# A change to a kernel

A Trainium2 kernel in raw Bass. Each change is traced through the code before it is run; then its result is given, and at the end why.

## The inputs

From the reference program:

~~~python
kernel_name = 'mk_flamingo_gated_d1_seqx_r4_825e32'
~~~

The reference program's inputs, by name, type and shape:

~~~text
x: float32 [4, 512, 512]
ctx_1024: float32 [4, 512, 256]
g_xattn: float32 [1]
g_ffn: float32 [1]
L0_xattn_Wq: float32 [128, 256]
L0_xattn_bq: float32 [128]
L0_xattn_Wk: float32 [128, 256]
L0_xattn_bk: float32 [128]
L0_ffn_W_up: float32 [2048, 512]
L0_ffn_W_gate: float32 [2048, 512]
L0_ffn_W_down: float32 [512, 2048]
~~~

## The kernel

This version passes the check below. Parts that the changes do not touch are left out, as marked.

~~~python
from contextlib import ExitStack
import concourse.bass as bass
from concourse import mybir
def gated_block_kernel(nc, x, xT, first, ctxT, wqkT, wugT, wdT, x1_dram, out):
    F32, F16, BF16 = mybir.dt.float32, mybir.dt.float16, mybir.dt.bfloat16
    ALU, ACT, AX = mybir.AluOpType, mybir.ActivationFunctionType, mybir.AxisListType
    P = 128
    NB, ROWS, DM = x.shape
    NC = ctxT.shape[2]
    KD = DM // P
    NT = ROWS // P
    NE = wdT.shape[1]
    WCOLS = NE * KD * P
    NABS = 4
    ACOLS = WCOLS // NABS
    NU = NE // 2
    NN = 2 * NU
    UC = 2 * KD * P
    LN_EPS, Q_EPS = 1e-5, 1e-8
    NWARM = 6
    FW = first.shape[2]
    XS = 2.0 ** 8
    HS = 2.0 ** -5
    MAGIC = 1.5 * 2.0 ** 23
# ... lines 25 to 27 left out
    with stack:
        def sb(name, shape, dt=F32):
            return stack.enter_context(nc.sbuf_tensor(name, shape, dt))
        def sem(name):
            return stack.enter_context(nc.semaphore(name))
# ... lines 33 to 46 left out
        NG = NB * NT
        small = sb("small", [P, 200])
        used = [0]
        def cut(n):
            used[0] += n
            return small[:, used[0] - n:used[0]]
# ... lines 53 to 72 left out
        pair = [stack.enter_context(nc.psum_tensor(f"pair{j}", [P, 1024], F32)) for j in range(4)]
        bank = [pair[j // 2][:, (j % 2) * 512:(j % 2 + 1) * 512] for j in range(8)]
# ... lines 75 to 105 left out
        s_c = {c: sem(f"s_c{c}") for c in ("11", "12", "22")}
        s_silu = {c: sem(f"s_silu{c}") for c in ("11", "12", "21", "22")}
        s_mul = {c: sem(f"s_mul{c}") for c in ("11", "12", "21", "22")}
        s_hi = {c: sem(f"s_hi{c}") for c in ("11", "12", "21", "22")}
        s_lo = {c: sem(f"s_lo{c}") for c in ("11", "12", "21", "22")}
        SUMS = ("S1", "S2", "S3", "S4")
        s_sh = {c: sem(f"s_sh{c}") for c in SUMS}
        s_shi = {c: sem(f"s_shi{c}") for c in SUMS}
        s_slo = {c: sem(f"s_slo{c}") for c in SUMS}
        s_tw, s_fin, s_ef = sem("s_tw"), sem("s_fin"), sem("s_ef")
        s_half = sem("s_half")
        s_dt, s_ev, s_shift = sem("s_dt"), sem("s_ev"), sem("s_shift")
        A11, A12, A21, A22, S1, S2, S4, S3 = range(8)
        T_ORDER = ("B11", "B21", "T3", "T1", "T2", "B22", "T4")
        T_ORDER_B = ("T3", "B11", "B21", "T1", "T2", "B22", "T4")
        PIECES = ("T3",)
        P_OF = {"B11": 1, "B21": 2, "T1": 5, "T2": 6, "B22": 3, "T3": 7, "T4": 4}
        T_BLK = {"B11": 0, "B21": 1, "B22": 2, "T1": 3, "T2": 4, "T3": 5, "T4": 6}
        HSLOT = {"11": 0, "12": 1, "21": 2, "22": 3}
        LAST_D = NN - 4
        FIN = ([(j, t) for j, first in ((1, 0), (1, 2), (6, 0), (5, 0), (7, 0), (2, 0), (3, 0), (4, 0)) for t in (first, first + 1)] +
               [(j, t) for j in (5, 2, 6, 3, 7, 4) for t in (2, 3)])
        OPERAND = {1: "11", 2: "21", 3: "S4", 4: "22", 5: "S1", 6: "S2", 7: "S3"}
        WEIGHT = {1: (0, 0), 2: (1, 0), 3: (1, 1), 4: "T4", 5: "T1", 6: "T2", 7: "T3"}
        TARGET = {1: (0, 0), 2: (0, 0), 3: (0, 1), 4: (1, 0), 5: (1, 1), 6: (0, 1), 7: (1, 1)}
        def t_done(n, blk):
            return T_ORDER.index(blk) + 1 if n < NU else 7 + T_ORDER_B.index(blk) + 1
        def x_tile(b, i):
            return x_sb[:, (b * NT + i) * DM:(b * NT + i + 1) * DM]
        def y_tile(b, i):
            return x_tile(b % 2, i)
        def rows(ap):
            return ap.rearrange("p (h n) -> p h n", h=2)
        def xn_tile(b, i):
            return xf[:, b * NT * DM:(b + 1) * NT * DM].rearrange("p (h n) -> p h n", h=2)[:, :, i * 256:(i + 1) * 256]
        def xf_half(b, h):
            return in_tiles(xf[:, (2 * b + h) * 1024:(2 * b + h + 1) * 1024])
        def in_tiles(block):
            return block.rearrange("p (i n) -> p i n", i=NT)
        def xb_block(lo, blk):
            return (xb_hi, xb_lo)[lo][:, T_BLK[blk] * 1024:(T_BLK[blk] + 1) * 1024]
        def d_tb_done(n, blk):
            return 32 if n < NU else 32 + 2 * NT * 16 if blk in PIECES else 64
        def f16_half(block, h):
            return in_tiles(block.bitcast(F16)[:, h * 1024:(h + 1) * 1024])
# ... lines 151 to 166 left out
        def at_batch(b):
            return at_sb[b % 2].rearrange("p (k m) -> p k m", k=KD)
        def pt_bank(b, i):
            return (ps_pt[0], ps_pt[1], ps_e[0], ps_e[1])[i] if b == 0 else ps_pt[i % 2]
        def e_bank(b, i):
            return (ps_x if b == 0 and i >= 2 else ps_e)[i % 2]
        def p_rows(b, i):
            if b == 0 and i >= 2:
                return at_sb[1][:, (i % 2) * DM:(i % 2 + 1) * DM]
            return p_sb[i % 2]
        def xt_tile(i):
            return xt_flat[:, i * KD * P:(i + 1) * KD * P].rearrange("p (k t) -> p k t", k=KD)
        def w_unit(m, u):
            return w_sb[:, m * WCOLS + u * UC:m * WCOLS + (u + 1) * UC]
        def a_unit(m, u):
            return wbf[:, m, u * 2 * UC:u * 2 * UC + UC]
        def a_blk(u, a):
            return wbf[:, :, u * 2 * UC + a * 256:u * 2 * UC + (a + 1) * 256]
        def h_part(n, c, lo):
            o = (HSLOT[c] + 4 * lo) * 512
            return h_ring[n % 4][:, o:o + 512]
        def sum_f32(c):
            return xf[:, 4096 + SUMS.index(c) * 512:4096 + (SUMS.index(c) + 1) * 512]
        def sum_part(n, c, lo):
            if c == "S1":
                return h_part(n, "12", lo)
            k = ((n - LAST_D) * 3 + SUMS.index(c) - 1) * 2 + lo
            for home, size in ((xt_flat, 8), (xf[:, 6144:8192], 8), (t3_flat, 4), (early, 4)):
                if k < size:
                    return home[:, k * 256:(k + 1) * 256].bitcast(F16)
                k -= size
        def hidden(n, c, lo):
            return h_part(n, c, lo) if c in HSLOT else sum_part(n, c, lo)
        def hidden_ready(n, c):
            return (s_lo[c], n + 1) if c in HSLOT else (s_slo[c], n - LAST_D + 1)
        def last_td(r, c):
            view = t_d[:, 8 * DM:16 * DM].rearrange("p (u r c n) -> p u r c n", u=4, r=2, c=2)
            return view[:, :, r, c, :]
        def last_t(blk):
            m, u = {"T1": (0, 0), "T2": (0, 4), "T3": (1, 0), "T4": (1, 4)}[blk]
            units = wbf[:, m, :].rearrange("p (u c) -> p u c", u=NU)
            return units[:, u:u + 4, A21 * 256:(A21 + 1) * 256]
        def fin_done(j, t):
            return FIN.index((j, t)) + 1
        def fin_bank(j, t):
            return bank[{1: (0, 1, 6, 7), 6: (0, 1, 6, 7), 7: (0, 1, 6, 7), 4: (0, 1, 6, 7),
                         5: (2, 3, 2, 3), 3: (2, 3, 2, 3), 2: (4, 5, 4, 5)}[j][t]][:, 0:256]
        def fin_rows(j, t):
            b, c = TARGET[j]
            return y_tile(b, t)[:, c * 256:(c + 1) * 256]
        def cb(n, c):
            return cbuf[c][n % len(cbuf[c])]
        def d_half_done(n, c):
            return n - 4 - n % 2 + (1 if c in ("12", "22") else 0) + 1
        def hold(eng, s, value):
            eng.wait_ge(s, value)
            eng.nop(nofuse=True)
        block = stack.enter_context(nc.Block())
        @block.sync
        def _(sp):
            def load_ctx(b):
                if b > 1:
                    sp.wait_ge(s_proj, 2 * (b - 1))
                sp.dma_start(ctx_sb, ctxT[b].rearrange("p c r -> p (c r)")).then_inc(d_ctx[b], 16)
            def load_x(b):
                sp.dma_start(x_sb[:, b * NT * DM:(b + 1) * NT * DM].rearrange("p (i n) -> p i n", i=NT),
                             x[b].rearrange("(i p) n -> p i n", p=P)).then_inc(d_x[b], 16)
            def load_xt(b, i):
                if b > 0:
                    sp.wait_ge(s_xm, (b - 1) * NT + i + 1)
                sp.dma_start(xt_tile(i), xT[b, i]).then_inc(d_xt[i], 16)
            def load_ug(m, c):
                sp.dma_start(w_sb[:, m * WCOLS + c * ACOLS:m * WCOLS + (c + 1) * ACOLS],
                             wugT[m][:, c * ACOLS:(c + 1) * ACOLS]).then_inc(d_w[m][c], 16)
            def down_cols(c):
                return wdT.rearrange("p e n -> p (e n)")[:, c * ACOLS:(c + 1) * ACOLS]
            def load_down(c):
                if c >= 2:
                    sp.wait_ge(s_abs, 2 * NABS + c)
                sp.dma_start(xf[:, (2 if c == 0 else 3) * ACOLS:(3 if c == 0 else 4) * ACOLS],
                             down_cols(c)).then_inc(d_w[2][c], 16)
            for c in range(NC):
                sp.dma_start(first_sb[:, c, :], first[:, c, :]).then_inc(d_first[c], 16)
            load_ctx(1)
            sp.dma_start(wqk[:, :, :, :], wqkT).then_inc(d_qk, 16)
# ... lines 252 to 272 left out
            def spill(g):
                sp.wait_ge(s_x1, g + 1)
                sp.dma_start(x1_dram[g // NT - 2, g % NT], x_tile(g // NT, g % NT)).then_inc(d_spill, 16)
            def stage_down(c):
                if c == 0:
                    sp.wait_ge(s_xm, NG)
                elif c == 1:
                    sp.wait_ge(s_td, 4)
                else:
                    sp.wait_ge(s_tda, c - 1)
                sp.dma_start(xt_flat[:, :], down_cols(c)).then_inc(d_dw, 16)
# ... lines 284 to 324 left out
            for blk in ("B11", "B21", "T1", "T2", "B22", "T3", "T4"):
                transpose_block(NU, blk)
            def store(b, i):
                sp.wait_ge(s_ev, 24 + b * NT + i + 1)
                return sp.dma_start(out[b, i * P:(i + 1) * P, :], y_tile(b, i))
            for b in range(2):
                for i in range(NT):
                    store(b, i).then_inc(d_half[b], 16)
                sp.wait_ge(d_half[b], 16 * NT)
                sp.wait_ge(d_spill, 16 * 8)
                sp.dma_start(x_sb[:, b * NT * DM:(b + 1) * NT * DM].rearrange("p (i n) -> p i n", i=NT),
                             x1_dram[b].rearrange("i p n -> p i n")).then_inc(d_re[b], 16)
            for b, t, j in ((2, 0, 3), (2, 1, 3), (3, 0, 4), (3, 1, 4), (2, 2, 3), (2, 3, 3), (3, 2, 4)):
                sp.wait_ge(s_ef, fin_done(j, t))
                sp.dma_start(out[b, t * P:(t + 1) * P, :], y_tile(b, t)).then_inc(d_out, 16)
            for c in (1, 0):
                sp.wait_ge(s_ef, fin_done((4, 7)[c], 3))
                sp.dma_start(out[3, 3 * P:4 * P, c * 256:(c + 1) * 256], y_tile(3, 3)[:, c * 256:(c + 1) * 256])\
                    .then_inc(d_out, 16)
            sp.wait_ge(d_out, 16 * 9)
        @block.gpsimd
        def _(pool):
            pool.memset(ones[:, :], 1.0).then_inc(s_ones, 1)
            pool.memset(ident[:, :], 0.0).then_inc(s_id, 1)
            pool.memset(mhalf, -0.5).then_inc(s_const, 1)
# ... lines 350 to 357 left out
            def step(ins):
                steps[0] += 1
                ins.then_inc(s_pool, 1)
                hold(pool, s_pool, steps[0])
            def coef(ins):
                coefs[0] += 1
                ins.then_inc(s_cf, 1)
                pool.wait_ge(s_cf, coefs[0])
            def rstd1(b, i):
                g = b * NT + i
                hold(pool, s_ln1, g + 1)
                step(pool.tensor_scalar(ve1[:, i:i + 1], mv1[:, i, 1:2], LN_EPS, 1.0, ALU.add, ALU.mult))
                step(pool.tensor_tensor(r1[:, i:i + 1], ve1[:, i:i + 1], mhalf, ALU.pow))
                step(pool.tensor_tensor(tr1[:, i:i + 1], r1[:, i:i + 1], tanh_sb[:, 0:1], ALU.mult))
                pool.tensor_scalar(km1[:, g:g + 1], mv1[:, i, 0:1], tr1[:, i:i + 1], -1.0, ALU.mult, ALU.mult)\
                    .then_inc(s_r1, 1)
            def rstd2(b, i):
                hold(pool, s_ln2, b * NT + i + 1)
                step(pool.tensor_scalar(ve2[:, i:i + 1], mv2[:, i, 1:2], LN_EPS, 1.0 / XS ** 2, ALU.add, ALU.mult))
                pool.tensor_tensor(r2[:, i:i + 1], ve2[:, i:i + 1], mhalf, ALU.pow).then_inc(s_r2, 1)
            def sum_1(u):
                hold(pool, s_tern, u + 1)
                if u == 2:
                    hold(pool, s_half, 1)
                pool.tensor_tensor(a_blk(u, S1), a_blk(u, A21), a_blk(u, A22), ALU.add).then_inc(s_sum, 1)
            def sum_2(u):
                hold(pool, s_sum, 4 * u + 1)
                pool.tensor_tensor(a_blk(u, S2), a_blk(u, S1), a_blk(u, A11), ALU.subtract).then_inc(s_sum, 1)
            def sum_4(u):
                hold(pool, s_sum, 4 * u + 2)
                pool.tensor_tensor(a_blk(u, S4), a_blk(u, A12), a_blk(u, S2), ALU.subtract).then_inc(s_sum, 1)
            def sum_3(u):
                pool.tensor_tensor(a_blk(u, S3), a_blk(u, A11), a_blk(u, A21), ALU.subtract).then_inc(s_sum, 1)
            pool.wait_ge(s_tanh, 1)
            pool.wait_ge(s_const, 4)
            rstd1(0, 0)
            rstd1(0, 1)
            for b in range(NB - 1):
                for i in range(NT):
# ... lines 397 to 401 left out
                    if b == 2 and i == 0:
                        pool.wait_ge(s_red, 2)
                        coef(pool.tensor_scalar(kap0[:, :], scale[:, 0:1], XS / HS, 0.0, ALU.mult, ALU.add))
                        coef(pool.tensor_tensor(kap[:, :], kap0[:, :], mone[:, :], ALU.pow))
                        pool.tensor_scalar(su[:, :], scale[:, 0:1], 1.0 / XS, 0.0, ALU.mult, ALU.add).then_inc(s_coef, 1)
            rstd1(NB - 1, 2)
            sum_1(0)
# ... lines 409 to 429 left out
            hold(pool, s_tl, t_done(NU, "T1"))
            pool.tensor_tensor(xf_half(3, 0), xf_half(3, 1), xf_half(3, 0), ALU.subtract).then_inc(s_t2, 1)
            hold(pool, s_t2, 2)
            pool.tensor_tensor(xf_half(2, 1), xf_half(2, 1), xf_half(3, 0), ALU.subtract).then_inc(s_t4, 1)
            hold(pool, s_tda, 3)
            hold(pool, d_tb["T3"], d_tb_done(NU, "T3"))
            hold(pool, s_sum, 4 * NU)
            pool.tensor_tensor(last_t("T1"), last_td(0, 1), last_td(0, 0), ALU.subtract).then_inc(s_tw, 1)
            pool.tensor_tensor(last_t("T3"), last_td(1, 1), last_td(0, 1), ALU.subtract).then_inc(s_tw, 1)
            hold(pool, s_tw, 1)
            pool.tensor_tensor(last_t("T2"), last_td(1, 1), last_t("T1"), ALU.subtract).then_inc(s_tw, 1)
            hold(pool, s_tw, 3)
            pool.tensor_tensor(last_t("T4"), last_td(1, 0), last_t("T2"), ALU.subtract).then_inc(s_tw, 1)
            def h_of(n, c):
                return cb(n, c)[:, 0:512]
            def low_s(n, c):
                hold(pool, s_shi[c], n - LAST_D + 1)
                pool.tensor_tensor(sum_part(n, c, 1), sum_f32(c), sum_part(n, c, 0), ALU.subtract).then_inc(s_slo[c], 1)
            for k in range(4):
                n = LAST_D + k
                hold(pool, s_mul["12"], n + 1)
                if k > 0:
                    hold(pool, s_slo["S3"], k)
                pool.tensor_tensor(sum_f32("S3"), h_of(n, "11"), h_of(n, "12"), ALU.subtract).then_inc(s_sh["S3"], 1)
                hold(pool, s_mul["22"], n + 1)
                if k > 0:
                    hold(pool, s_slo["S1"], k)
                pool.tensor_tensor(sum_f32("S1"), h_of(n, "12"), h_of(n, "22"), ALU.add).then_inc(s_sh["S1"], 1)
                hold(pool, s_sh["S3"], k + 1)
                if k > 0:
                    hold(pool, s_slo["S2"], k)
                pool.tensor_tensor(sum_f32("S2"), h_of(n, "22"), sum_f32("S3"), ALU.subtract).then_inc(s_sh["S2"], 1)
                low_s(n, "S3")
                hold(pool, s_mul["21"], n + 1)
                hold(pool, s_sh["S2"], k + 1)
                if k > 0:
                    hold(pool, s_slo["S4"], k)
                pool.tensor_tensor(sum_f32("S4"), h_of(n, "21"), sum_f32("S2"), ALU.subtract).then_inc(s_sh["S4"], 1)
                low_s(n, "S4")
        @block.tensor
        def _(pe):
            def project(b, m):
                if m == 0:
                    pe.wait_ge(d_ctx[b], 16)
                for c in range(NC):
                    last = pe.matmul((ps_q, ps_k)[m], wqk[:, c, m, :], ctx_sb[:, c * ROWS:(c + 1) * ROWS],
                                     start=(c == 0), stop=(c == NC - 1))
                last.then_inc(s_proj, 1)
            def energy(b, i):
                if b == 0 and i == 0:
                    pe.wait_ge(s_k0, 2)
                    pe.wait_ge(s_q0, 1)
                elif b == 0 and i == 2:
                    pe.wait_ge(s_qk, 2)
                elif i == 0:
                    pe.wait_ge(s_qk, b * 2 + 2)
                if i >= 2 and b > 0:
                    pe.wait_ge(s_exp, b * NT + i - 1)
                pe.matmul(e_bank(b, i), q_sb[:, i * P:(i + 1) * P], k_sb, start=True, stop=True).then_inc(s_e, 1)
            def transpose_p(b, i):
                if b == 0 and i > 0:
                    pe.wait_ge(s_pn0, i)
                else:
                    pe.wait_ge(s_pn, max(b - 1, 0) * NT + i + 1 + (b > 0))
                if b > 0:
                    pe.wait_ge(s_at, b * NT + i - (i > 0))
                for k in range(KD):
                    cols = slice(k * P, (k + 1) * P)
                    last = pe.transpose(pt_bank(b, i)[:, cols], p_rows(b, i)[:, cols], ident[:, :])
                last.then_inc(s_pt, 1)
            def mix(b, i):
# ... lines 501 to 512 left out
                last.then_inc(s_xm, 1)
            def total(lo, hi, count, at):
                pe.wait_ge(s_abs, count)
                pe.matmul(at[:, 0:hi - lo], ones[:, :], wabs[:, lo:hi], start=True, stop=True).then_inc(s_tot, 1)
            pe.wait_ge(s_ones, 1)
            for _ in range(NWARM):
# ... lines 519 to 580 left out
            def product1(n):
# ... lines 582 to 592 left out
                if n >= 4:
                    pe.wait_ge(s_ev, 4 * min(n - 3, LAST_D))
                product(n, 1, ps_c[n % 2], A11, "B11", True)
            def product2(n):
                if n == 0:
                    pe.wait_ge(s_exp, NG)
                else:
                    pe.wait_ge(s_c["11"], n)
                product(n, 2, ps_y, A12, "B21", True)
            def product5(n):
                if n == 0:
                    pe.wait_ge(s_x1, NG)
                else:
                    pe.wait_ge(s_c["12"], n)
                if n < NU:
                    pe.wait_ge(s_sum, 4 * n + 1)
                product(n, 5, ps_z, S1, "T1", True)
            def product6(n):
                pe.wait_ge(s_cp1, n + 1)
                if n < NU:
                    pe.wait_ge(s_sum, 4 * n + 2)
                product(n, 6, ps_c[n % 2], S2, "T2", False)
            def product3(n):
                pe.wait_ge(s_cp5, n + 1)
                if n < NU:
                    pe.wait_ge(s_sum, 4 * n + 3)
                product(n, 3, ps_z, S4, "B22", False)
            def product7(n):
                pe.wait_ge(s_cu2, n + 1)
                if n < NU:
                    pe.wait_ge(s_sum, 4 * n + 4)
                product(n, 7, ps_c[n % 2], S3, "T3", False)
            def product4(n):
                pe.wait_ge(s_c["22"], n + 1)
                product(n, 4, ps_c[n % 2], A22, "T4", False)
            def expand(dst, units, b, i, first, last, lo_col=0, hi_col=DM):
                for n in units:
                    for r in range(2):
# ... lines 631 to 643 left out
            def down_half(n):
                q, h = (n - 3) // 2, (n - 3) % 2
                for i in range(NT):
                    if i < 2:
                        pe.wait_ge(s_mul["21"], n)
                    else:
                        pe.wait_ge(s_ev, 4 * (n - 3) + i - 1)
                    expand(ps_c[(n - 1) % 2][:, (i % 2) * 512:(i % 2 + 1) * 512], (2 * q, 2 * q + 1), h, i, True, True)
# ... lines 652 to 655 left out
                product6(n)
                product3(n)
                if n >= 3:
                    down_half(n)
                product7(n)
                product1(n + 1)
                product2(n + 1)
                product5(n + 1)
                product4(n)
            n = NN - 1
            ends = (NN - 4, NN - 3, NN - 2)
            def final(j, t, units, first, last):
                for u in units:
                    c = OPERAND[j]
                    ready, count = hidden_ready(u, c)
                    pe.wait_ge(ready, count)
                    w = WEIGHT[j]
                    cols = last_t(w)[:, u - LAST_D, :] if j >= 4 else last_td(*w)[:, u - LAST_D, :]
                    for lo in range(2):
                        ins = pe.matmul(fin_bank(j, t), hidden(u, c, lo)[:, t * P:(t + 1) * P], cols,
                                        start=first and u == units[0] and lo == 0,
                                        stop=last and u == units[-1] and lo == 1, skip_group_check=j in (3, 4, 6, 7))
                if last:
                    ins.then_inc(s_fin, 1)
            product6(n)
            product3(n)
            product7(n)
            pe.wait_ge(s_mul["21"], n)
            pe.wait_ge(s_ev, 4 * LAST_D)
            for t in range(2):
                final(1, t, ends + (n,), True, True)
            product4(n)
            pe.wait_ge(s_tw, 4)
            pe.wait_ge(s_c["11"], NN)
            for t in range(2):
                final(5, t, ends, True, False)
            for t in range(2):
                pe.wait_ge(s_ef, fin_done(1, t))
                final(6, t, ends, False, False)
            pe.wait_ge(s_c["12"], NN)
            for t in range(2):
                final(2, t, ends, True, False)
            pe.wait_ge(s_mul["21"], NN)
            for t in range(2, 4):
                final(1, t, ends + (n,), True, True)
            for t in range(2):
                final(6, t, (n,), False, True)
            for t in range(2):
                final(5, t, (n,), False, True)
            for t in range(2):
                pe.wait_ge(s_ef, fin_done(6, t))
                final(7, t, ends + (n,), False, True)
            for t in range(2):
                final(2, t, (n,), False, True)
            for t in range(2):
                pe.wait_ge(s_ef, fin_done(5, t))
                final(3, t, ends + (n,), False, True)
            for t in range(2):
                pe.wait_ge(s_ef, fin_done(7, t))
                final(4, t, ends + (n,), False, True)
            for t in range(2, 4):
                pe.wait_ge(s_ef, fin_done(3, t - 2))
                final(5, t, ends + (n,), True, True)
            for t in range(2, 4):
                pe.wait_ge(s_ef, fin_done(2, t - 2))
                final(2, t, ends + (n,), True, True)
            for t in range(2, 4):
                pe.wait_ge(s_ef, fin_done(1, t))
                final(6, t, ends + (n,), False, True)
            for t in range(2, 4):
                pe.wait_ge(s_ef, fin_done(5, t))
                final(3, t, ends + (n,), False, True)
            for t in range(2, 4):
                pe.wait_ge(s_ef, fin_done(6, t))
                final(7, t, ends + (n,), False, True)
            for t in range(2, 4):
                pe.wait_ge(s_ef, fin_done(7, t))
                final(4, t, ends + (n,), False, True)
        @block.scalar
        def _(act):
            def sum_abs(m, c):
                act.wait_ge(d_w[m][c], 16)
                if m < 2:
                    src = w_sb[:, m * WCOLS + c * ACOLS:m * WCOLS + (c + 1) * ACOLS]
                else:
                    src = xf[:, (2 if c == 0 else 3) * ACOLS:(3 if c == 0 else 4) * ACOLS]
                k = m * NABS + c
                if 2 <= k < 2 * NABS:
                    act.wait_ge(s_abs, k - 1)
                junk = src if m == 2 else (xb_hi, xb_lo)[k % 2][:, 5 * 1024:7 * 1024]
                act.activation(junk, src, ACT.Abs,
                               accum_out=wabs[:, m * NABS + c:m * NABS + c + 1]).then_inc(s_abs, 1)
            def bias_qk(b, m):
                if m == 0 and b > 0:
                    act.wait_ge(s_e, b * NT)
                act.wait_ge(s_proj, (b - 1) * 2 + m + 1)
                act.activation((q_sb, k_sb)[m], (ps_q, ps_k)[m], ACT.Identity,
                               bias=bqk_sb[:, m:m + 1]).then_inc(s_qk, 1)
            def exp_row(b, i):
                if b > 0:
                    act.wait_ge(s_pt, b * NT + i - 1)
                act.wait_ge(s_max, b * NT + i + 1)
                act.activation(p_rows(b, i), e_bank(b, i), ACT.Exp, bias=nmax[:, i:i + 1],
                               accum_out=zsum[:, i:i + 1]).then_inc(s_exp, 1)
            def norm_p(b, i):
                act.wait_ge(s_rz, b * NT + i + 1)
                act.activation(p_rows(b, i), p_rows(b, i), ACT.Copy, scale=rz[:, i:i + 1]).then_inc(s_pn, 1)
            def copy_at(b, i):
                act.wait_ge(s_pt, b * NT + i + 1)
                act.activation(at_batch(b)[:, :, i * P:(i + 1) * P],
                               pt_bank(b, i).rearrange("p (k m) -> p k m", k=KD), ACT.Copy).then_inc(s_at, 1)
            def round_unit(u):
                act.wait_ge(s_inv, 1)
                for m in range(2):
                    act.activation(w_unit(m, u), w_unit(m, u), ACT.Identity, bias=magic,
                                   scale=inv[:, m:m + 1]).then_inc(s_round, 1)
            def sign_unit(u):
                act.wait_ge(s_round, 2 * u + 2)
                act.activation(wbf[:, :, u * 2 * UC:u * 2 * UC + UC],
                               w_sb[:, :].rearrange("p (m c) -> p m c", m=2)[:, :, u * UC:(u + 1) * UC],
                               ACT.Sign, bias=nmagic).then_inc(s_tern, 1)
            def sign_part(u, m):
                act.wait_ge(s_round, 2 * u + m + 1)
                ins = act.activation(a_unit(m, u), w_unit(m, u), ACT.Sign, bias=nmagic)
                if m == 1:
                    ins.then_inc(s_tern, 1)
                else:
                    ins.then_inc(s_half, 1)
            def high_t(n, blk, src):
                before = ({"B22": "B11", "T3": "B21", "T2": "T3"} if n < NU else
                          {"B22": "B11", "T2": "B11", "T4": "B21"}).get(blk)
                if before:
                    act.wait_ge(d_tb[before], d_tb_done(n, before))
                act.activation(stage(n, blk, 0), src, ACT.Copy).then_inc(s_th, 1)
# ... lines 790 to 880 left out
            def silu(n, c):
                if c == "21":
                    act.wait_ge(s_p[4], n + 1)
                    if n > 0:
                        act.wait_ge(s_lo["21"], n)
                    if n > LAST_D:
                        act.wait_ge(s_sh["S4"], n - LAST_D)
                    src = ps_c[n % 2][:, 0:512]
                else:
                    act.wait_ge(s_c[c], n + 1)
                    src = cb(n, c)[:, 0:512]
                if n == 0:
                    act.wait_ge(s_coef, 1)
                act.activation(cb(n, c)[:, 0:512], src, ACT.Silu, scale=su[:, :]).then_inc(s_silu[c], 1)
            def high_h(n, c):
                act.wait_ge(s_mul[c], n + 1)
                if n >= 4:
                    act.wait_ge(s_dt, 4 * d_half_done(n, c))
                act.activation(h_part(n, c, 0), cb(n, c)[:, 0:512], ACT.Copy).then_inc(s_hi[c], 1)
            def high_s(n, c):
                act.wait_ge(s_sh[c], n - LAST_D + 1)
                if c == "S1":
                    act.wait_ge(s_dt, 4 * d_half_done(n, "12"))
                act.activation(sum_part(n, c, 0), sum_f32(c), ACT.Copy).then_inc(s_shi[c], 1)
            def copy_1(n):
                act.wait_ge(s_p[1], n + 1)
                if n == 0:
                    act.wait_ge(s_tl, t_done(0, "T2"))
                else:
                    act.wait_ge(s_lo["11"], n)
                if n > LAST_D:
                    act.wait_ge(s_sh["S3"], n - LAST_D)
                act.activation(cb(n, "11"), ps_c[n % 2][:, :], ACT.Copy).then_inc(s_cp1, 1)
            def copy_u2(n):
                act.wait_ge(s_p[6], n + 1)
                if n == 0:
                    act.wait_ge(s_tl, t_done(0, "T4"))
                else:
                    act.wait_ge(s_lo["12"], min(n, LAST_D))
                if n > LAST_D:
                    act.wait_ge(s_sh["S1"], n - LAST_D)
                act.activation(cb(n, "12"), ps_c[n % 2][:, :], ACT.Copy).then_inc(s_cu2, 1)
            def copy_5(n):
                act.wait_ge(s_p[5], n + 1)
                if n == 0:
                    act.wait_ge(s_tl, t_done(0, "T1"))
                elif n == 1:
                    act.wait_ge(s_tl, t_done(0, "B22"))
                else:
                    act.wait_ge(s_lo["22"], n - 1)
                if n > LAST_D + 1:
                    act.wait_ge(s_sh["S2"], n - LAST_D - 1)
                act.activation(cb(n, "22"), ps_z[:, :], ACT.Copy).then_inc(s_cp5, 1)
            def shift(b, i):
                act.wait_ge(s_ev, 4 * {0: 2, 1: 5, 2: 8, 3: 9}[b] + i + 1)
                act.activation(y_tile(b, i), y_tile(b, i), ACT.Identity, bias=km1[:, b * NT + i:b * NT + i + 1])\
                    .then_inc(s_shift, 1)
            def round_down(c):
                act.wait_ge(d_dw, 16 * (c + 1))
                act.wait_ge(s_inv, 2)
                act.activation(xt_flat[:, :], xt_flat[:, :], ACT.Identity, bias=magic, scale=inv[:, 2:3])\
                    .then_inc(s_dround, 1)
            def sign_down(c):
                act.wait_ge(s_dround, c)
                act.wait_ge(d_spill, 16 * 8)
                act.wait_ge(s_x2n, NG if c > 1 else 3 * NT)
                act.activation(t_d[:, c * ACOLS:(c + 1) * ACOLS], xt_flat[:, :], ACT.Sign, bias=nmagic).then_inc(s_tda, 1)
# ... lines 948 to 951 left out
            high_t(0, "T4", xf_half(0, 1))
            sign_part(2, 1)
            copy_5(0)
            copy_u2(0)
            silu(0, "11")
            for n in range(NN):
                down = n >= 3
                if n > 0:
                    silu(n - 1, "21")
                    copy_u2(n)
                if n == 7:
                    shift(0, 0)
                if n > LAST_D:
                    high_s(n - 1, "S1")
                    high_s(n - 1, "S2")
                if n > 0:
                    high_h(n - 1, "21")
                high_h(n, "11")
                if n == 7:
                    shift(0, 1)
                silu(n, "12")
                if n == 0:
                    round_unit(3)
                if n == 1:
                    sign_unit(3)
                if n == 3:
                    round_unit(4)
                    sign_unit(4)
                if n == 4:
                    round_unit(5)
# ... lines 982 to 1040 left out
        def _(dve):
            def row_max(b, i):
                dve.wait_ge(s_e, b * NT + i + 1)
                dve.tensor_reduce(nmax[:, i:i + 1], e_bank(b, i), AX.X, ALU.max, negate=True).then_inc(s_max, 1)
            def row_rsum(b, i):
                hold(dve, s_exp, b * NT + i + 1)
                dve.reciprocal(rz[:, i:i + 1], zsum[:, i:i + 1]).then_inc(s_rz, 1)
            marks = [0]
            def stats1(b, i):
                if i == 0:
                    hold(dve, d_x[b], 16)
                dve.bn_stats(st1[:, i, :], x_tile(b, i)).then_inc(s_bs, 1)
                marks[0] += 1
                return marks[0]
            def aggregate1(b, i, mark):
                hold(dve, s_bs, mark)
                dve.bn_aggr(mv1[:, i, :], st1[:, i, :]).then_inc(s_ln1, 1)
            def make_x1(b, i):
                hold(dve, s_r1, b * NT + i + 1)
                dve.wait_ge(s_xm, b * NT + i + 1)
                dve.scalar_tensor_tensor(x_tile(b, i), ps_x[i % 2], tr1[:, i:i + 1], x_tile(b, i),
                                         ALU.mult, ALU.add).then_inc(s_x1, 1)
            def stats2(b, i):
                hold(dve, s_x1, b * NT + i + 1)
                dve.bn_stats(st2[:, i, :], x_tile(b, i)).then_inc(s_bs, 1)
                marks[0] += 1
                return marks[0]
            def aggregate2(b, i, mark):
                hold(dve, s_bs, mark)
                dve.bn_aggr(mv2[:, i, :], st2[:, i, :]).then_inc(s_ln2, 1)
            def norm_x1(b, i):
                g = b * NT + i
                if b >= 2:
                    dve.wait_ge(s_abs, 2 * NABS + (1 if b == 2 else 4))
                hold(dve, s_r2, g + 1)
                dve.tensor_scalar(xn_tile(b, i), rows(x_tile(b, i)), mv2[:, i, 0:1], r2[:, i:i + 1],
                                  ALU.subtract, ALU.mult).then_inc(s_x2n, 1)
            def weight_scale(lo, hi, at, before):
                dve.wait_ge(s_tot, 1 if lo == 0 else 2)
                dve.tensor_reduce(wred[:, lo:hi], at[:, 0:(hi - lo) * NABS].rearrange("p (m c) -> p m c", m=hi - lo),
                                  AX.X, ALU.add).then_inc(s_red, 1)
                hold(dve, s_red, before + 1)
                dve.tensor_scalar(scale[:, lo:hi], wred[:, lo:hi], 1.0 / (P * WCOLS), Q_EPS, ALU.mult, ALU.add)\
                    .then_inc(s_red, 1)
                hold(dve, s_red, before + 2)
                dve.reciprocal(inv[:, lo:hi], scale[:, lo:hi]).then_inc(s_inv, 1)
                dve.tensor_scalar(thr[:, lo:hi], scale[:, lo:hi], 0.5, None, ALU.mult).then_inc(s_red, 1)
                dve.tensor_scalar(nthr[:, lo:hi], scale[:, lo:hi], -0.5, None, ALU.mult).then_inc(s_thr, 1)
            def low_t(n, blk, src):
                hold(dve, s_th, t_done(n, blk))
                dve.tensor_tensor(stage(n, blk, 1), src, stage(n, blk, 0), ALU.subtract).then_inc(s_tl, 1)
# ... lines 1092 to 1102 left out
            for b in range(NB):
                last = b == NB - 1
                for i in range(NT):
# ... lines 1106 to 1132 left out
                    if b == 2:
# ... lines 1134 to 1141 left out
                        if i == 3:
                            hold(dve, s_t1, 1)
                            hold(dve, s_tl, t_done(0, "B11"))
                            dve.tensor_tensor(xf_half(0, 0), t3_sb, xf_half(0, 0), ALU.add).then_inc(s_t2, 1)
                    if last:
                        if i == 0:
# ... lines 1148 to 1157 left out
            def add_11(n):
                dve.wait_ge(s_p[2], n + 1)
                hold(dve, s_cp1, n + 1)
                dve.tensor_tensor(cb(n, "11"), ps_y[:, :], cb(n, "11"), ALU.add).then_inc(s_c["11"], 1)
            def add_12(n):
                dve.wait_ge(s_p[3], n + 1)
                hold(dve, s_cu2, n + 1)
                dve.tensor_tensor(cb(n, "12"), ps_z[:, :], cb(n, "12"), ALU.add).then_inc(s_c["12"], 1)
            def add_22(n):
                dve.wait_ge(s_p[7], n + 1)
                hold(dve, s_cp5, n + 1)
                dve.tensor_tensor(cb(n, "22"), ps_c[n % 2][:, :], cb(n, "22"), ALU.add).then_inc(s_c["22"], 1)
            def make_h(n, c):
                hold(dve, s_silu[c], n + 1)
                gate = ps_c[n % 2][:, 512:1024] if c == "21" else cb(n, c)[:, 512:1024]
                dve.scalar_tensor_tensor(cb(n, c)[:, 0:512], cb(n, c)[:, 0:512], kap[:, :], gate,
                                         ALU.mult, ALU.mult).then_inc(s_mul[c], 1)
            def low_h(n, c):
                hold(dve, s_hi[c], n + 1)
                dve.tensor_tensor(h_part(n, c, 1), cb(n, c)[:, 0:512], h_part(n, c, 0), ALU.subtract)\
                    .then_inc(s_lo[c], 1)
            def low_s(n, c):
                hold(dve, s_shi[c], n - LAST_D + 1)
                dve.tensor_tensor(sum_part(n, c, 1), sum_f32(c), sum_part(n, c, 0), ALU.subtract).then_inc(s_slo[c], 1)
            def ternary_down(e):
                if e == 0:
                    hold(dve, d_spill, 16 * 8)
                    hold(dve, s_thr, 2)
                    hold(dve, s_red, 6)
                    hold(dve, d_dw, 16)
                else:
                    hold(dve, s_td, e)
                part, tmp = xt_flat[:, e * DM:(e + 1) * DM], t_tmp
                dve.tensor_scalar(tmp, part, nthr[:, 2:3], None, ALU.is_lt).then_inc(s_beld, 1)
                hold(dve, s_beld, e + 1)
                dve.scalar_tensor_tensor(t_d[:, e * DM:(e + 1) * DM], part, thr[:, 2:3], tmp,
                                         ALU.is_gt, ALU.subtract).then_inc(s_td, 1)
            def evict(k, at, b, i):
                dve.wait_ge(s_dt, k + 1)
                if k == 0:
                    hold(dve, s_coef, 2)
                if 32 <= k < 40 and i == 0:
                    hold(dve, d_re[b % 2], 16)
                if 16 <= k < 20:
                    hold(dve, s_shift, k - 16 + 1)
                if 28 <= k < 32:
                    hold(dve, s_shift, k - 24 + 1)
                if 40 <= k < 48:
                    hold(dve, s_shift, k - 40 + 9)
                dve.scalar_tensor_tensor(y_tile(b, i), at, c_out[:, :], y_tile(b, i), ALU.mult, ALU.add)\
                    .then_inc(s_ev, 1)
            def evict_half(n, i):
                q, h = (n - 3) // 2, (n - 3) % 2
                evict(4 * (n - 3) + i, ps_c[(n - 1) % 2][:, (i % 2) * 512:(i % 2 + 1) * 512], h if q < 4 else 2 + h, i)
            def final_evict(j, t):
                dve.wait_ge(s_fin, fin_done(j, t))
                held = {2: 1, 3: 6, 7: 5}.get(j)
                if held:
                    hold(dve, s_ef, fin_done(held, t))
                dve.scalar_tensor_tensor(fin_rows(j, t), fin_bank(j, t), c_out[:, :], fin_rows(j, t),
                                         ALU.mult, ALU.add).then_inc(s_ef, 1)
            add_11(0)
            weight_scale(2, 3, ps_pt[0], 3)
            for n in range(NN - 1):
                down = 3 <= n
                if n > 0:
                    make_h(n - 1, "21")
                if n == 3:
# ... lines 1226 to 1236 left out
                if down:
# ... lines 1238 to 1243 left out
                    if n == 5:
                        hold(dve, s_t3, 2)
                        dve.tensor_tensor(xf_half(3, 0), xf_half(3, 0), xf_half(2, 0), ALU.subtract).then_inc(s_t1, 1)
                    if n == 6:
                        low_t(NU, "B21", xf_half(2, 1))
# ... lines 1249 to 1271 left out
                if n == 4:
                    norm_x1(NB - 1, 2)
                    norm_x1(NB - 1, 3)
                    hold(dve, s_x2n, NG)
                    dve.wait_ge(d_tb["T4"], d_tb_done(0, "T4"))
                    dve.tensor_tensor(t3_sb, xf_half(3, 1), xf_half(3, 0), ALU.subtract).then_inc(s_t3, 1)
                if n == 5:
                    hold(dve, s_t1, 2)
                    low_t(NU, "B11", xf_half(2, 0))
                if n in (0, 1):
                    ternary_down(n)
                if n == 2:
                    ternary_down(2)
            n = NN - 1
            make_h(n - 1, "21")
            make_h(n, "11")
            add_12(n)
            low_h(n, "11")
            add_22(n)
            make_h(n, "12")
            low_s(n - 1, "S1")
            low_s(n - 1, "S2")
            final_evict(1, 0)
            make_h(n, "22")
            final_evict(1, 1)
            low_h(n - 1, "21")
            low_h(n, "22")
            make_h(n, "21")
            low_s(NN - 1, "S1")
            low_s(NN - 1, "S2")
            low_h(NN - 1, "21")
            for j, t in FIN[2:]:
                final_evict(j, t)
def kernel(x, ctx_1024, g_xattn, g_ffn, L0_xattn_Wq, L0_xattn_bq, L0_xattn_Wk, L0_xattn_bk,
           L0_ffn_W_up, L0_ffn_W_gate, L0_ffn_W_down):
    import numpy as np
    import concourse.bacc as bacc
    from concourse.bass_utils import run_bass_kernel_spmd
    P = 128
    f = np.ascontiguousarray
    x, ctx = np.asarray(x), np.asarray(ctx_1024)
    NB, T, D = x.shape
    C = ctx.shape[2]
    E = L0_ffn_W_up.shape[0]
    def in_chunks(w):
        return np.asarray(w).reshape(E // P, P, D // P, P).transpose(3, 0, 2, 1).reshape(P, -1)
    wqk = np.stack([np.asarray(L0_xattn_Wq).T, np.asarray(L0_xattn_Wk).T], 1)
    extra = np.stack([np.asarray(L0_xattn_bq), np.asarray(L0_xattn_bk),
                      np.broadcast_to(np.asarray(g_xattn)[0], P), np.broadcast_to(np.asarray(g_ffn)[0], P)], 1)
    arrays = {
        "x": f(x),
        "xT": f(x.reshape(NB, T // P, P, D // P, P).transpose(0, 1, 4, 3, 2)),
        "first": f(np.concatenate([wqk.reshape(C // P, P, 2, P)[:, :, ::-1].reshape(C // P, P, 2 * P),
                                   ctx[0].T.reshape(C // P, P, T),
                                   np.broadcast_to(extra, (C // P, P, 4))], 2).transpose(1, 0, 2)),
        "ctxT": f(ctx.reshape(NB, T, C // P, P).transpose(0, 3, 2, 1)),
        "wqkT": f(wqk.reshape(C // P, P, 2, P).transpose(1, 0, 2, 3)),
        "wugT": f(np.stack([in_chunks(L0_ffn_W_up), in_chunks(L0_ffn_W_gate)])),
        "wdT": f(np.asarray(L0_ffn_W_down).T.reshape(E // P, P, D).transpose(1, 0, 2)),
    }
    nc = bacc.Bacc("TRN2", target_bir_lowering=False, num_devices=1)
    aps = [nc.dram_tensor(f"in_{n}", a.shape, mybir.dt.from_np(a.dtype), kind="ExternalInput").ap()
           for n, a in arrays.items()]
    x1_dram = nc.dram_tensor("x1_dram", (2, T // P, P, D), mybir.dt.float32, kind="Internal").ap()
    out = nc.dram_tensor("out", (NB, T, D), mybir.dt.float32, kind="ExternalOutput").ap()
    gated_block_kernel(nc, *aps, x1_dram, out)
    r = run_bass_kernel_spmd(nc, [{f"in_{n}": a for n, a in arrays.items()}], core_ids=[0])
    return r.results[0]["out"]
~~~

## The check

Each version is built for the chip and then run in the instruction-level simulator with its race detector on. The run must end, and the outputs must be finite and agree with the reference within bounds. A version can fail by a data race, a semaphore race, a deadlock, NaN or inf, wrong values, a read of memory that it has not written, or a refusal by the build. The simulator fills memory that was never written with NaN and refuses most reads of bytes that still belong to an earlier tile.

## Change 1, to the kernel above

~~~diff
--- before.py
+++ after.py
@@ -123,8 +123,7 @@
         T_BLK = {"B11": 0, "B21": 1, "B22": 2, "T1": 3, "T2": 4, "T3": 5, "T4": 6}
         HSLOT = {"11": 0, "12": 1, "21": 2, "22": 3}
         LAST_D = NN - 4
-        FIN = ([(j, t) for j, first in ((1, 0), (1, 2), (6, 0), (5, 0), (7, 0), (2, 0), (3, 0), (4, 0)) for t in (first, first + 1)] +
-               [(j, t) for j in (5, 2, 6, 3, 7, 4) for t in (2, 3)])
+        FIN = [(j, t) for j in (1, 6, 5, 7, 2, 3, 4) for t in range(NT)]
         OPERAND = {1: "11", 2: "21", 3: "S4", 4: "22", 5: "S1", 6: "S2", 7: "S3"}
         WEIGHT = {1: (0, 0), 2: (1, 0), 3: (1, 1), 4: "T4", 5: "T1", 6: "T2", 7: "T3"}
         TARGET = {1: (0, 0), 2: (0, 0), 3: (0, 1), 4: (1, 0), 5: (1, 1), 6: (0, 1), 7: (1, 1)}
@@ -209,8 +208,9 @@
         def fin_done(j, t):
             return FIN.index((j, t)) + 1
         def fin_bank(j, t):
-            return bank[{1: (0, 1, 6, 7), 6: (0, 1, 6, 7), 7: (0, 1, 6, 7), 4: (0, 1, 6, 7),
-                         5: (2, 3, 2, 3), 3: (2, 3, 2, 3), 2: (4, 5, 4, 5)}[j][t]][:, 0:256]
+            if j in (1, 6, 7, 4):
+                return bank[t][:, 0:256]
+            return bank[(4 if j in (5, 3) else 6) + t // 2][:, (t % 2) * 256:(t % 2 + 1) * 256]
         def fin_rows(j, t):
             b, c = TARGET[j]
             return y_tile(b, t)[:, c * 256:(c + 1) * 256]
@@ -334,7 +334,7 @@
                 sp.wait_ge(d_spill, 16 * 8)
                 sp.dma_start(x_sb[:, b * NT * DM:(b + 1) * NT * DM].rearrange("p (i n) -> p i n", i=NT),
                              x1_dram[b].rearrange("i p n -> p i n")).then_inc(d_re[b], 16)
-            for b, t, j in ((2, 0, 3), (2, 1, 3), (3, 0, 4), (3, 1, 4), (2, 2, 3), (2, 3, 3), (3, 2, 4)):
+            for b, t, j in ((2, 0, 3), (2, 1, 3), (2, 2, 3), (2, 3, 3), (3, 0, 4), (3, 1, 4), (3, 2, 4)):
                 sp.wait_ge(s_ef, fin_done(j, t))
                 sp.dma_start(out[b, t * P:(t + 1) * P, :], y_tile(b, t)).then_inc(d_out, 16)
             for c in (1, 0):
@@ -445,7 +445,7 @@
             def low_s(n, c):
                 hold(pool, s_shi[c], n - LAST_D + 1)
                 pool.tensor_tensor(sum_part(n, c, 1), sum_f32(c), sum_part(n, c, 0), ALU.subtract).then_inc(s_slo[c], 1)
-            for k in range(4):
+            for k in range(3):
                 n = LAST_D + k
                 hold(pool, s_mul["12"], n + 1)
                 if k > 0:
@@ -665,16 +665,17 @@
             n = NN - 1
             ends = (NN - 4, NN - 3, NN - 2)
             def final(j, t, units, first, last):
+                c, w = OPERAND[j], WEIGHT[j]
+                if t == 0:
+                    ready, count = hidden_ready(units[-1], c)
+                    pe.wait_ge(ready, count)
                 for u in units:
-                    c = OPERAND[j]
-                    ready, count = hidden_ready(u, c)
-                    pe.wait_ge(ready, count)
-                    w = WEIGHT[j]
-                    cols = last_t(w)[:, u - LAST_D, :] if j >= 4 else last_td(*w)[:, u - LAST_D, :]
+                    cols = last_t(w)[:, u - LAST_D, :] if j >= 4 else last_td(*w)[:, u - LAST_D, :] if j < 3 else \
+                        last_td(1, 1)[:, u - LAST_D, :]
                     for lo in range(2):
                         ins = pe.matmul(fin_bank(j, t), hidden(u, c, lo)[:, t * P:(t + 1) * P], cols,
                                         start=first and u == units[0] and lo == 0,
-                                        stop=last and u == units[-1] and lo == 1, skip_group_check=j in (3, 4, 6, 7))
+                                        stop=last and u == units[-1] and lo == 1, skip_group_check=True)
                 if last:
                     ins.then_inc(s_fin, 1)
             product6(n)
@@ -682,53 +683,33 @@
             product7(n)
             pe.wait_ge(s_mul["21"], n)
             pe.wait_ge(s_ev, 4 * LAST_D)
-            for t in range(2):
+            pe.wait_ge(s_c["11"], NN)
+            for t in range(NT):
                 final(1, t, ends + (n,), True, True)
             product4(n)
             pe.wait_ge(s_tw, 4)
-            pe.wait_ge(s_c["11"], NN)
-            for t in range(2):
+            pe.wait_ge(s_c["12"], NN)
+            for t in range(NT):
                 final(5, t, ends, True, False)
-            for t in range(2):
+            for t in range(NT):
                 pe.wait_ge(s_ef, fin_done(1, t))
                 final(6, t, ends, False, False)
-            pe.wait_ge(s_c["12"], NN)
-            for t in range(2):
+            pe.wait_ge(s_mul["21"], NN)
+            for t in range(NT):
                 final(2, t, ends, True, False)
-            pe.wait_ge(s_mul["21"], NN)
-            for t in range(2, 4):
-                final(1, t, ends + (n,), True, True)
-            for t in range(2):
+            for t in range(NT):
                 final(6, t, (n,), False, True)
-            for t in range(2):
+            for t in range(NT):
                 final(5, t, (n,), False, True)
-            for t in range(2):
+            for t in range(NT):
                 pe.wait_ge(s_ef, fin_done(6, t))
                 final(7, t, ends + (n,), False, True)
-            for t in range(2):
+            for t in range(NT):
                 final(2, t, (n,), False, True)
-            for t in range(2):
+            for t in range(NT):
                 pe.wait_ge(s_ef, fin_done(5, t))
                 final(3, t, ends + (n,), False, True)
-            for t in range(2):
-                pe.wait_ge(s_ef, fin_done(7, t))
-                final(4, t, ends + (n,), False, True)
-            for t in range(2, 4):
-                pe.wait_ge(s_ef, fin_done(3, t - 2))
-                final(5, t, ends + (n,), True, True)
-            for t in range(2, 4):
-                pe.wait_ge(s_ef, fin_done(2, t - 2))
-                final(2, t, ends + (n,), True, True)
-            for t in range(2, 4):
-                pe.wait_ge(s_ef, fin_done(1, t))
-                final(6, t, ends + (n,), False, True)
-            for t in range(2, 4):
-                pe.wait_ge(s_ef, fin_done(5, t))
-                final(3, t, ends + (n,), False, True)
-            for t in range(2, 4):
-                pe.wait_ge(s_ef, fin_done(6, t))
-                final(7, t, ends + (n,), False, True)
-            for t in range(2, 4):
+            for t in range(NT):
                 pe.wait_ge(s_ef, fin_done(7, t))
                 final(4, t, ends + (n,), False, True)
         @block.scalar
@@ -961,12 +942,15 @@
                     copy_u2(n)
                 if n == 7:
                     shift(0, 0)
+                if n == NN - 1:
+                    high_h(n, "11")
                 if n > LAST_D:
                     high_s(n - 1, "S1")
                     high_s(n - 1, "S2")
                 if n > 0:
                     high_h(n - 1, "21")
-                high_h(n, "11")
+                if n < NN - 1:
+                    high_h(n, "11")
                 if n == 7:
                     shift(0, 1)
                 silu(n, "12")
@@ -1283,24 +1267,44 @@
                 if n == 2:
                     ternary_down(2)
             n = NN - 1
+            def last_sum(c, a, b, op):
+                hold(dve, s_slo[c], 3)
+                dve.tensor_tensor(sum_f32(c), a, b, op).then_inc(s_sh[c], 1)
+            def h_of(c):
+                return cb(n, c)[:, 0:512]
             make_h(n - 1, "21")
             make_h(n, "11")
             add_12(n)
+            low_h(n - 1, "21")
             low_h(n, "11")
             add_22(n)
             make_h(n, "12")
             low_s(n - 1, "S1")
+            make_h(n, "22")
+            hold(dve, s_mul["12"], NN)
+            last_sum("S3", h_of("11"), h_of("12"), ALU.subtract)
+            final_evict(1, 0)
+            final_evict(1, 1)
             low_s(n - 1, "S2")
-            final_evict(1, 0)
-            make_h(n, "22")
-            final_evict(1, 1)
-            low_h(n - 1, "21")
+            final_evict(1, 2)
+            hold(dve, s_mul["22"], NN)
+            last_sum("S1", h_of("12"), h_of("22"), ALU.add)
+            final_evict(1, 3)
+            make_h(n, "21")
+            hold(dve, s_sh["S3"], 4)
+            last_sum("S2", h_of("22"), sum_f32("S3"), ALU.subtract)
+            low_s(n, "S1")
+            low_s(n, "S2")
+            hold(dve, s_mul["21"], NN)
+            hold(dve, s_sh["S2"], 4)
+            last_sum("S4", h_of("21"), sum_f32("S2"), ALU.subtract)
+            low_s(n, "S3")
+            low_h(n, "21")
+            for t in range(NT):
+                final_evict(6, t)
+            low_s(n, "S4")
             low_h(n, "22")
-            make_h(n, "21")
-            low_s(NN - 1, "S1")
-            low_s(NN - 1, "S2")
-            low_h(NN - 1, "21")
-            for j, t in FIN[2:]:
+            for j, t in FIN[2 * NT:]:
                 final_evict(j, t)
 def kernel(x, ctx_1024, g_xattn, g_ffn, L0_xattn_Wq, L0_xattn_bq, L0_xattn_Wk, L0_xattn_bk,
            L0_ffn_W_up, L0_ffn_W_gate, L0_ffn_W_down):
~~~

### Trace

1. The hunks, in order.
 - `FIN` becomes seven products by four tiles, in the order 1, 6, 5, 7, 2, 3, 4. It numbers `s_fin` and `s_ef`.
 - `fin_bank`: products 1, 6, 7, 4 use `bank[t]`, columns 0:256. Products 5 and 3 use `bank[4 + t//2]`, and 2 uses `bank[6 + t//2]`, two 256-column tiles to a bank.
 - SP store order: batch 2 first, then batch 3.
 - Pool: `for k in range(3)`, so the last unit's four sums leave Pool.
 - `final`: one wait, at t == 0, for `units[-1]`; `skip_group_check=True` for every product; weights written differently.
 - PE tail: all four tiles together; the waits on `s_c["11"]`, `s_c["12"]` and `s_mul["21"]` move; the second pass over t = 2, 3 goes.
 - Scalar: `high_h(n, "11")` moves ahead of the sums when n = NN-1.
 - DVE tail: `last_sum` is added, and the `low_*` and `final_evict` calls are reordered.

2. Does `FIN` match the increment order? PE increments `s_fin` only where `last` is true: 1 (counts 1-4), 6 (5-8), 5 (9-12), 7 (13-16), 2 (17-20), 3 (21-24), 4 (25-28). DVE evicts 1, then 6, then `FIN[2 * NT:]`, which is 5, 7, 2, 3, 4. Both agree with `FIN`. The stores wait on `fin_done(3, t)`, `fin_done(4, t)` and, for one half of the last tile, `fin_done(7, 3)`, with nine `d_out` increments as before. Numbering holds.

3. Which banks are free when `final` starts? The assignments of `ps_c`, `ps_y`, `ps_z` are left out. The old waits suggest them: banks 0,1 were used after `s_mul["21"] >= n` (`ps_c[0]`); 2,3 after `s_c["11"] >= NN` (`ps_y`, read by `add_11`); 4,5 after `s_c["12"] >= NN` (`ps_z`, read by `add_12`); 6,7 after `s_mul["21"] >= NN` (`ps_c[1]`). The new code waits for `s_c["11"]` before product 1 takes banks 0-3, for `s_c["12"]` before product 5 takes 4,5, and for `s_mul["21"]` before product 2 takes 6,7. `product4(n)` writes `ps_c[1]`, which product 1 does not touch. The placement closes on those three waits and the unchanged `s_mul["21"] >= n`.

4. Dropped per-unit waits: `final(5, t, ends, ...)` waits only for `s_slo["S1"] >= 3`. Each counter rises in unit order, so the last unit covers the earlier ones, and tile 0 precedes tiles 1-3 on PE's in-order matmuls. Weights: j < 3 gives `last_td(*w)`, and j = 3 gives `last_td(1, 1)`, equal to `WEIGHT[3]`. Unchanged in value.

5. The moved sums. `last_sum("S3")` overwrites `sum_f32("S3")`, which Pool's k = 2 S2 sum reads. DVE has passed `low_h(n - 1, "21")`, which needs `s_hi["21"]`; Scalar does that after `high_s(n - 1, "S2")`, which waits for `s_sh["S2"] >= 3`. That read is over. `last_sum("S2")` overwrites what Pool's k = 2 S4 sum reads; `make_h(n, "21")` comes first, and `silu(n, "21")` waits for `s_sh["S4"] >= n - LAST_D`, which is 3. Also ordered. The fourth increments of `s_sh` and `s_slo` follow a hold on `s_slo[c] >= 3`, so two engines never mix their counts. For same-engine reads, the holds on `s_mul["12"]`, `s_mul["22"]`, `s_sh["S3"]`, `s_mul["21"]` and `s_sh["S2"]` precede the sums that use them.

6. Is there a cycle? Scalar's `high_h(NN-1, "11")` needs `make_h(n, "11")`, which DVE does second, after `make_h(n - 1, "21")`, whose silu Scalar issued earlier in the same trip. `low_h(n - 1, "21")` needs sums for k = 2, which need `s_slo >= 2` only. PE's product 1 needs `s_lo["11"] >= NN`, given before `final_evict(1, 0)`. `final(6, t, (n,))` needs `s_slo["S2"] >= 4`, given before `final_evict(6, t)`. Scalar's order after the loop is left out; the printed lines show no cycle.

7. Two tiles in one bank: does a start flag for one tile harm the other? `fin_bank(5, 0)` is `bank[4][:, 0:256]` and `fin_bank(5, 1)` is `bank[4][:, 256:512]`, the same 2 KiB bank and all four quadrants. `for t in range(NT): final(5, t, ends, True, False)` runs as follows.
 - t = 0: the first matmul has `start`, five more accumulate; the bits of columns 0:256 are set and the sum of three units stands there.
 - t = 1: its first matmul has `start`. The Trainium skill's PSUM page states that such a matmul clears the written-bits of the whole bank over the quadrants written, not only of its own columns, leaving the data. Columns 0:256 now hold data with clear bits.
 - t = 2, 3: the same in bank 5.

8. What does the next write find? `final(5, t, (n,), False, True)` for t = 0 has `start=False`. Its first matmul (lo = 0) meets clear bits on columns 0:256 and overwrites; the second (lo = 1) adds. The result is the last unit alone: units NN-4, NN-3, NN-2 are lost. Tile 1 keeps its bits and is right. Tile 2 loses its sum in the same way, and tile 3 is right.

9. Product 2 repeats it: `final(2, t, ends, True, False)` puts tiles 0,1 in bank 6 and 2,3 in bank 7, then `final(2, t, (n,), False, True)` overwrites tiles 0 and 2. Product 3 then accumulates onto the damaged bank 4 and 5 tiles. So (1,1), (0,1) and (0,0) of tiles 0 and 2 are short by three quarters of those products' last four units. In the old code every product-5 and product-2 tile open at once had its own bank. `skip_group_check=True` now also covers 5 and 2, so the group check does not report them. The lost values are finite.

10. A second consequence of the shared bank: after `final(5, 0, (n,))` raises `s_fin` to 9, DVE's `final_evict(5, 0)` may read bank 4 while PE writes tile 1 into bank 4. No wait separates them. The PSUM page warns that disjoint columns of one bank still collide. The bytes do not overlap, so it counts only where banks are compared, and the overlap depends on timing. Product 3 waits only for its own tile's `fin_done(5, t)`, so it has the same exposure, as does product 2.

11. Weighing. The cleared bits of steps 7-9 follow from PE's program order alone and occur on every schedule. The bank overlap of step 10 is possible rather than certain. The forecast is that the run ends, with finite outputs whose tiles 0 and 2 miss most of products 5 and 2; a bank conflict report is the runner-up.

Verdict before the run: it gives wrong values (chance of passing: 9 in 100).

### Result

The version failed with a data race.

~~~text
PsumBankConflict: PSUM bank conflict (core 0): DVE READ(pair2) and the earlier PE WRITE(pair2) both use PSUM bank 4, partitions 0-31, and nothing orders them: the earlier instruction is PE instruction #1584 and engine DVE is only synchronized with PE instructions through #1582.
Prior Instruction I-3039 :  PE Matmult out=[dt.float32@pair2_set+256:[[1024, 128], [1, 256]]] in=[dt.bfloat16@w_sb_set+6656:[[32768, 128], [1, 256]], dt.float16@sh_set+14976:[[16384, 128], [1, 128]]] start_tensor_calc=False stop_tensor_calc=True tile_size=(128, 128) tile_position=(0, 0)  update:S[s_fin]++1
Current Instruction I-5226 : DVE TensorScalarPtr wait:S[s_fin]>=9 out=[dt.float32@x_sb_set+2304:[[8192, 128], [1, 256]]] in=[dt.float32@pair2_set:[[1024, 128], [1, 256]], dt.float32@small_set+154:[[200, 128], [1, 1]], dt.float32@x_sb_set+2304:[[8192, 128], [1, 256]]] op0=AluOpType.mult reverse0=False op1=AluOpType.add reverse1=False apply_transpose=False is_tensor_scalar_addr=False is_scalar_tensor_tensor=True is_tensor_tensor_scan=False negate_second_output=False  update:S[s_ef]++1
~~~

## Trying a fix

Step 10 found this. `s_fin`>=9 is `fin_done(5, 0)`: it orders DVE I-5226 through PE #1582, while tile 1's #1584 (I-3039) writes `pair2`+256, also bank 4. Reads must wait for the bank's pair of tiles, product 3 for both evictions. Steps 7-9's start flag needs mending too.

~~~diff
--- before.py
+++ after.py
@@ -675,5 +675,5 @@
                     for lo in range(2):
                         ins = pe.matmul(fin_bank(j, t), hidden(u, c, lo)[:, t * P:(t + 1) * P], cols,
-                                        start=first and u == units[0] and lo == 0,
+                                        start=first and u == units[0] and lo == 0 and (j == 1 or t % 2 == 0),
                                         stop=last and u == units[-1] and lo == 1, skip_group_check=True)
                 if last:
@@ -708,5 +708,5 @@
                 final(2, t, (n,), False, True)
             for t in range(NT):
-                pe.wait_ge(s_ef, fin_done(5, t))
+                pe.wait_ge(s_ef, fin_done(5, t | 1))
                 final(3, t, ends + (n,), False, True)
             for t in range(NT):
@@ -1195,5 +1195,5 @@
                 evict(4 * (n - 3) + i, ps_c[(n - 1) % 2][:, (i % 2) * 512:(i % 2 + 1) * 512], h if q < 4 else 2 + h, i)
             def final_evict(j, t):
-                dve.wait_ge(s_fin, fin_done(j, t))
+                dve.wait_ge(s_fin, fin_done(j, t | 1 if j in (2, 3, 5) else t))
                 held = {2: 1, 3: 6, 7: 5}.get(j)
                 if held:
~~~

Products 5, 2 and 3 are read only after both tiles of a bank are written, and product 3 writes only after both product-5 tiles are evicted. The awaited PE work never depends on the eviction that waits, so no cycle appears. Only even tiles of products 5 and 2 clear the bank's bits; odd tiles then overwrite clear columns. The remaining risk is a fault in the unprinted Scalar tail or later stores that this conflict hid. Chance of passing: 88 in 100.

The patched version passed the check.

The run confirms that the three hunks together pass the check; the patched version was not run on a chip. They cure the fault with real orderings and give up the overlap of an even tile's eviction with PE's writes to its odd neighbour in products 5, 2 and 3, and of an odd product-5 tile's eviction with product 3's writes to its even neighbour. No hunk was tested alone, so the start-flag hunk is supported by the bit rule, not by a failing run. The printed lines show no other place to mend.

## Why change 1 failed

The deciding rule is the message's, and the Trainium skill's PSUM page agrees: engines are kept apart by bank and 32-partition quadrant, not by column. Before the change, product-5 tiles that were open together had separate banks. On a chip, that page reports `PSUM_COLLISION` and wrong read data when such accesses overlap, even in disjoint columns.

The trace in hindsight. Step 10 found the exact pair, but step 11 ranked it second as "possible rather than certain". That treats a conflict as needing the accesses to overlap in time. The check reports same-bank accesses that nothing orders, and the wait on `fin_done(5, 0)` orders none of tile 1's matmuls for the last unit. The report ended the run before any outputs were compared. Step 10's "it counts only where banks are compared" left open what the message settles: this check compares banks.

Steps 7 to 9 rest on the PSUM page's rule for the start flag. No run showed their wrong values, because the bank conflict was reported first and the patched version mends both. In the patched version the odd tiles of products 5 and 2 have no `start`, so their first matmul finds bits that the even tile cleared and overwrites, and the even tile keeps its own bits.

To carry over. When a change packs two accumulation tiles into one PSUM bank on the same quadrants, check that every eviction of one is ordered, before or after, against each of PE's writes to the other, and that no second `start` falls between a tile's passes. An unordered pair from two engines on one bank and quadrant is reported during the run, before any comparison of values.
